# A change to a kernel

A Trainium2 kernel in raw Bass. Each change is traced through the code before it is run; then its result is given, and at the end why.

## The inputs

The reference program's inputs, by name, type and shape:

~~~text
x: float32 [16, 128, 256]
ctx_1024: float32 [16, 128, 256]
fside_BxS2_0: float32 [16, 128]
g_xattn: float32 [1]
g_ffn: float32 [1]
L0_xattn_Wq: float32 [256, 256]
L0_xattn_bq: float32 [256]
L0_xattn_Wk: float32 [256, 256]
L0_xattn_bk: float32 [256]
L0_xattn_Wv: float32 [256, 256]
L0_xattn_bv: float32 [256]
L0_xattn_Wo: float32 [256, 256]
L0_xattn_bo: float32 [256]
L0_xattn_alpha_pos: float32 [16]
L0_xattn_alpha_neg: float32 [16]
L0_xattn_gamma: float32 []
L0_xattn_delta: float32 []
L0_ffn_gate_w: float32 [256, 8]
L0_ffn_gate_b: float32 [8]
L0_ffn_w1: float32 [8, 256, 1024]
L0_ffn_b1: float32 [8, 1024]
L0_ffn_w2: float32 [8, 1024, 256]
L0_ffn_b2: float32 [8, 256]
L0_ffn_ws1: float32 [256, 1024]
L0_ffn_bs1: float32 [1024]
L0_ffn_ws2: float32 [1024, 256]
L0_ffn_bs2: float32 [256]
~~~

## The kernel

This version passes the check below. Parts that the changes do not touch are left out, as marked.

~~~python
import concourse.bass as bass
from concourse import mybir
from contextlib import ExitStack
P = 128
B, T, D = 16, 128, 256
H, HD = 16, 16
E, HID = 8, 1024
N = B * T
DC = D // P
HC = HID // P
R = 4
HR = H // R
# ... lines 13 to 18 left out
TILES = N * TOPK // TR + E - 1
GROUPS = N // 512
CLAMP = 0.2
EPS = 1e-5
ROW = D + 2
WS = 2 * 2 * DC * HID
W_FIRST = 16512
W_LAST = W_FIRST + 2 * (P - 1)
W1H, W1L, W2H, W2L = (k * DC * HID for k in range(4))
EARLY = 4
PIECES = 4 * (1 + E)
NOW = 4 * EARLY
DEEP = 3
# ... lines 32 to 38 stand in the diff
DISPATCH_PIECES_AT = (1, 3)
PIECES_AT = (3, 4, 6, 8)
VECTOR_PIECES = range(NOW + 4, PIECES - 4)
HIGHS_AT = (10, 11, 13, 14, 16, 17, 19, 20, 22, 24, 26, 28)
LOWS_AT = (11, 12, 14, 15, 17, 18, 20, 21, 23, 25, 27, 29)
ROWS_AT = (10, 11, 12, 13, 14, 15, 16, 18, 19, 20, 21, 22)
# ... lines 45 to 50 left out
C_EVEN, C_ODD = 2 * P, 2 * P + 1
C_IOTA = 2 * P + 2
C_TOK = C_IOTA + E
C_PAD = C_TOK + B
C_TILE = C_PAD + TH
C_I32 = C_TILE + TILES
# ... lines 57 to 63 stand in the diff
V_AP, V_AN, V_GAMMA, V_DELTA, V_GX, V_GF = 0, H, 2 * H, 2 * H + 1, 2 * H + 2, 2 * H + 3
V_GB = 2 * H + 4
V_BS2 = V_GB + E
# ... lines 67 to 73 stand in the diff
    with ExitStack() as ctx:
        def sb(name, shape, dt=fp32):
            return ctx.enter_context(nc.sbuf_tensor(name, shape, dt))
        def sem(name):
            return ctx.enter_context(nc.semaphore(name))
        W = sb("W", [P, (1 + E) * WS], bf16)
        xres = sb("xres", [P, (B - 4 + E) * D])
        xT2 = sb("xT2", [P, 2 * DC * N], bf16)
        stage = sb("stage", [P, 2 * HID])
        hbuf = sb("hbuf", [P, DEEP, 512])
        hsplit = sb("hsplit", [P, DEEP, 2, 512], bf16)
        cst = sb("cst", [P, C_N])
        col = sb("col", [P, K_N])
# ... lines 87 to 90 left out
        ident = cst[:, C_ID:C_ID + P]
        top = [EARLY * WS]
        def under(n, dt=fp32):
            size = n * (2 if dt == fp32 else 1)
            at = top[0]
            top[0] += size
            assert top[0] <= (1 + E) * WS
            v = W[:, at:at + size]
# ... lines 99 to 108 stand in the diff
        on = under(D)
        oT = under(2 * DC * T, bf16)
        sc_all = under(R * HR * T)
        pt_all = under(3 * 2 * DC * D, bf16)
        wo_b = under(2 * DC * D, bf16)
        xh2 = under(D)
        lg = under(B * E).rearrange("p (b e) -> p b e", e=E)
        sc = [sc_all[:, r * HR * T:(r + 1) * HR * T] for r in range(R)]
        xh = sc_all[:, 0:4 * D]
        brst = sc_all[:, 4 * D:8 * D]
        pTh = [pt_all[:, 2 * i * HR * T:(2 * i + 1) * HR * T] for i in range(2)]
        pTl = [pt_all[:, (2 * i + 1) * HR * T:(2 * i + 2) * HR * T] for i in range(2)]
        late = W[:, (EARLY - 1) * WS:EARLY * WS].bitcast(fp32)
# ... lines 122 to 128 left out
        def wp_at(k, part):
            if k == 3:
                return wo_b[:, part * DC * D:(part + 1) * DC * D]
            return pt_all[:, (2 * k + part) * DC * D:(2 * k + part + 1) * DC * D]
        def wp_c(k, part, c):
            return wp_at(k, part)[:, c * D:(c + 1) * D]
        def ct_at(g, part, c):
            return ctb[g % 2][:, (part * DC + c) * T4:(part * DC + c + 1) * T4]
        def xT_at(part, c):
            return xTb[:, (part * DC + c) * T4:(part * DC + c + 1) * T4]
        def q_at(part, c):
            return xT2[:, (part * DC + c) * N:(part * DC + c + 1) * N]
        def kz_at(part, e, c):
            at = ((part * 2 + e) * DC + c) * N
            return kz[:, at:at + N]
        def v_at(part):
            return v17[:, part * B * H * VW:(part + 1) * B * H * VW].rearrange("p (b h d) -> p b h d", b=B, h=H)
        def x2_at(part, b):
            return xT2[:, part * DC * N:(part + 1) * DC * N].rearrange("p (c n) -> p c n", c=DC)[:, :, b * T:(b + 1) * T]
# ... lines 148 to 168 left out
        mx = sb("mx", [P, 2, 2 * HR])
        rs = sb("rs", [P, H])
# ... lines 171 to 173 left out
        apn = sb("apn", [P, 2, H])
        aph = sb("aph", [P, H], bf16)
        bs2t = row[:, V_BS2:V_BS2 + D]
        top = [E * WS]
        mx8, ix8f, oh0, oh1, ca0, ca1, offs = (
            under(B * E).rearrange("p (b e) -> p b e", e=E) for k in range(7))
        ix8 = ix8f.bitcast(u32)
        oh, ca = [oh0, oh1], [ca0, ca1]
        upto, shares = (under(E * E).rearrange("p (e f) -> p e f", f=E) for k in range(2))
        tcmp = under(TILES * E).rearrange("p (j e) -> p j e", e=E)
        selm = under(B * E, bf16).rearrange("p (b e) -> p b e", e=E)
        pay = under(4 * TOPK * ROW).rearrange("p (n k d) -> p n k d", n=4, k=TOPK)
# ... lines 186 to 209 left out
        ld_st = [sem(f"ld_st{k}") for k in range(2)]
        pad_ready, pad_written = sem("pad_ready"), sem("pad_written")
        setup_act, setup_dve, setup_pool = sem("setup_act"), sem("setup_dve"), sem("setup_pool")
        ln1_stat, ln1_rstd = sem("ln1_stat"), sem("ln1_rstd")
        converted, converted_v, biased_y = sem("converted"), sem("converted_v"), sem("biased_y")
        w_hi, w_lo, rows_ready, ones_ready = sem("w_hi"), sem("w_lo"), sem("rows_ready"), sem("ones_ready")
        ct_hi, ct_lo, xh_ready = sem("ct_hi"), sem("ct_lo"), sem("xh_ready")
        xT_ps, xT_hi, xT_lo = sem("xT_ps"), sem("xT_hi"), sem("xT_lo")
# ... lines 218 to 225 stand in the diff
                                                        sem("y_ps"), sem("x1_ready"))
        dve_own, pool_own = sem("dve_own"), sem("pool_own")
        ln2_stat, ln2_rstd = sem("ln2_stat"), sem("ln2_rstd")
        xh2_ready, x2T_ps, x2_hi, x2_lo, gate_ps = (sem("xh2_ready"), sem("x2T_ps"), sem("x2_hi"),
                                                    sem("x2_lo"), sem("gate_ps"))
        wd_ready, we_ready, sel_ready, rank_ps, routed = (sem("wd_ready"), sem("we_ready"), sem("sel_ready"),
# ... lines 232 to 243 left out
        conv_hi = sem("conv_hi")
# ... lines 245 to 270 left out
        def piece_converted(eng, m):
            if m in VECTOR_PIECES:
                eng.wait_ge(converted_v, m - VECTOR_PIECES[0] + 1)
            else:
                eng.wait_ge(converted, m + 1 - (len(VECTOR_PIECES) if m > VECTOR_PIECES[0] else 0))
        def piece_at(i, k):
            return i * 2 * DC * HID + k * HID
# ... lines 278 to 281 left out
        def _(sp):
            def load_x(k):
                sp.dma_start(xres[:, k * 4 * D:(k + 1) * 4 * D].rearrange("p (b d) -> p b d", d=D),
                             x[4 * k:4 * k + 4].rearrange("b p d -> p b d")).then_inc(ld_x[k], 16)
            def load_proj(k):
                sp.dma_start(wst_at(k).rearrange("p (c d) -> p c d", d=D),
                             wproj[k].rearrange("(c p) d -> p c d", p=P)).then_inc(ld_wp[k], 16)
            def load_ctx(g):
                if g >= 2:
                    sp.wait_ge(ct_lo, g - 1)
                sp.dma_start(ctf[g % 2].rearrange("p (c t) -> p c t", c=DC),
                             ctxT[:, :, g * T4:(g + 1) * T4].rearrange("c p t -> p c t")).then_inc(ld_ct[g % 2], 16)
            def load_frac(b):
# ... lines 295 to 300 stand in the diff
                    piece_converted(sp, m - 2)
                sp.dma_start(stage[:, k * HID:(k + 1) * HID], wts[m * P:(m + 1) * P, :]).then_inc(ld_st[k], 16)
            def write_pads(j, n):
                for k in range(TH):
                    sp.dma_start(xs_dram.rearrange("(j k p) d -> k p j d", k=TH, p=P)[k][:, j:j + n, :],
                                 padt[:, k:k + 1, :].to_broadcast([P, n, ROW])).then_inc(pad_written, 16)
            sp.dma_start(cst[:], consts).then_inc(ld_cst, 16)
            load_ctx(0)
            load_proj(1)
            sp.dma_start(row[:], rows.to_broadcast([P, V_N])).then_inc(ld_row, 16)
            load_x(0)
            load_proj(2)
            sp.wait_ge(brow_zero, 1)
            sp.dma_start(brst[0:2, :], brow.to_broadcast([2, 4 * D])).then_inc(ld_brow, 16)
# ... lines 315 to 317 left out
            sp.dma_start(col[:], cols).then_inc(ld_col, 16)
            load_frac(0)
            load_frac(1)
            load_proj(3)
            load_x(2)
            load_x(3)
            load_frac(2)
            load_frac(3)
            load_piece(0, 0)
# ... lines 327 to 337 stand in the diff
            for k in range(TH):
                sp.dma_start(out[N + k * P:N + (k + 1) * P, :], padt[:, 0, 0:D]).then_inc(pad_written, 16)
            def store_group(g):
                sp.wait_ge(acc_ready, g + 1)
                sp.dma_start(out[g * 512:(g + 1) * 512, :].rearrange("(t p) d -> p t d", p=P),
# ... lines 343 to 346 left out
            load_pieces(NOW, NOW + 7)
            store_group(0)
            load_pieces(NOW + 7, NOW + 11)
            store_group(1)
            load_pieces(NOW + 11, PIECES - 4)
            for k in range(4):
                sp.wait_ge(dispatched[k], 16 * TOPK * B // 4)
            sp.wait_ge(out_written[0], 16)
            def load_tile(j, par):
                if not first(j, 2):
                    sp.wait_ge(xsT_ps, j - 1)
                sp.dma_start(xs[par].rearrange("p (t d) -> p t d", d=D),
                             xs_dram[bass.ds(j * TR, TR), 0:D].rearrange("(t p) d -> p t d", p=P)).then_inc(xs_in[par], 16)
            load_tile(0, 0)
            load_tile(1, 1)
            sp.dma_start(meta[:], xs_dram.rearrange("(j p) d -> p j d", p=P)[:, :, D:ROW]).then_inc(meta_in, 16)
# ... lines 363 to 366 left out
            sp.wait_ge(out_written[3], 16)
            sp.dma_start(b2f, b2.to_broadcast([P, E * D])).then_inc(ld_b2, 16)
# ... lines 369 to 373 left out
            with sp.Fori(3, TILES // 2) as i:
# ... lines 375 to 378 left out
        def _(pool):
            own = [0]
            def link(ins):
                own[0] += 1
                ins.then_inc(pool_own, 1)
                pool.wait_ge(pool_own, own[0])
            def inverse_deviation(rstd, mv, lo, hi):
                link(nc.gpsimd.tensor_scalar(rstd[:, lo:hi], mv[:, lo:hi, 1], EPS, None, ALU.add))
# ... lines 387 to 392 left out
            def context_low(g):
# ... lines 394 to 396 left out
                nc.gpsimd.tensor_tensor(ctb[g % 2][:, DC * T4:2 * DC * T4], ctf[g % 2], ctb[g % 2][:, 0:DC * T4],
                                        ALU.subtract).then_inc(ct_lo, 1)
            def deviation4(g):
                pool.wait_ge(ln1_stat, 4 * (g + 1))
                link(inverse_deviation(rstd1, mv1, 4 * g, 4 * g + 4))
                link(nc.gpsimd.tensor_tensor(nmr[:, 4 * g:4 * g + 4], mv1[:, 4 * g:4 * g + 4, 0], rstd1[:, 4 * g:4 * g + 4], ALU.mult))
                nc.gpsimd.tensor_scalar(nmr[:, 4 * g:4 * g + 4], nmr[:, 4 * g:4 * g + 4], -1.0, None, ALU.mult).then_inc(ln1_rstd, 1)
            def deviation2(b):
                pool.wait_ge(ln2_stat, b + 1)
                link(inverse_deviation(rstd2, mv2, b, b + 1))
                link(nc.gpsimd.tensor_tensor(nmr2[:, b:b + 1], mv2[:, b:b + 1, 0], rstd2[:, b:b + 1], ALU.mult))
# ... lines 408 to 424 stand in the diff
                pool.wait_ge(conv_hi, 2 * i + k + 1)
                nc.gpsimd.tensor_tensor(lo, stage[:, k * HID:(k + 1) * HID], hi, ALU.subtract).then_inc(converted, 1)
            context_low(0)
            deviation4(0)
            pool.wait_ge(ld_cst, 16)
            nc.gpsimd.tensor_copy(padt[:, :, D + 1:D + 2], cst[:, C_PAD:C_PAD + TH].rearrange("p (k o) -> p k o", o=1)).then_inc(pad_ready, 1)
            nc.gpsimd.memset(v_at(0)[:, :, :, HD:VW], 1.0)
            nc.gpsimd.memset(v_at(1)[:, :, :, HD:VW], 0.0).then_inc(ones_ready, 1)
# ... lines 433 to 453 stand in the diff
            for m in range(POOL_SPLITS):
                if m == 2:
                    deviation2(B - 1)
                pool.wait_ge(sh_hi, m + 1)
                nc.gpsimd.tensor_tensor(hsplit[:, m % DEEP, 1, :], hbuf[:, m % DEEP, :], hsplit[:, m % DEEP, 0, :],
                                        ALU.subtract).then_inc(sh_ready[0], 1)
                if m in POOL_PIECES_AT:
                    q = NOW + POOL_PIECES_AT.index(m)
                    piece_low(q // 2, q % 2)
            pool.wait_ge(pad_written, PADS)
            for b in range(B):
                pool.wait_ge(pay_ready, b + 1)
                for k in range(TOPK):
                    nc.gpsimd.indirect_dma_start(
                        xs_dram, bass.IndirectOffsetOnAxis(place[:, b % 4, k:k + 1], axis=0),
                        pay[:, b % 4, k, :], None).then_inc(dispatched[b % 4], 16)
                if b in DISPATCH_PIECES_AT:
                    q = NOW + 2 + DISPATCH_PIECES_AT.index(b)
                    piece_low(q // 2, q % 2)
            for g in range(GROUPS):
                pool.wait_ge(out_written[g], 16)
            def add_tile(j, par):
                wait_alone(pool, "pool", y_ready, j + 1)
                for t in range(TH):
# ... lines 478 to 480 left out
                    nc.gpsimd.indirect_dma_start(
                        out, bass.IndirectOffsetOnAxis(idu[:, par, t:t + 1], axis=0),
                        ysb[par][t], None, compute_op=ALU.add).then_inc(added[t], 16)
            for j in range(4):
                piece_low((PIECES - 4 + j) // 2, j % 2)
# ... lines 486 to 493 left out
        def _(act):
            def weight_high(k):
                act.wait_ge(ld_wp[k], 16)
                if k == 0:
                    act.wait_ge(setup_dve, 1)
                    nc.scalar.activation(wp_at(k, 0), wst_at(k), ACT.Copy, scale=gs[:, 0:1]).then_inc(w_hi, 1)
                else:
                    nc.scalar.activation(wp_at(k, 0), wst_at(k), ACT.Copy).then_inc(w_hi, 1)
            def context_high(g):
# ... lines 503 to 505 left out
                nc.scalar.activation(ctb[g % 2][:, 0:DC * T4], ctf[g % 2], ACT.Copy).then_inc(ct_hi, 1)
            def keys_high(g, o):
                act.wait_ge(k_ps, DC * g + o + 1)
                for e in range(2):
                    ins = nc.scalar.activation(kz_at(0, e, o)[:, g * T4:(g + 1) * T4], bank[2 + o][:], ACT.Copy,
                                               scale=cst[:, C_EVEN + e:C_EVEN + e + 1])
                ins.then_inc(kz_hi, 1)
            def inputs_high(g, c):
# ... lines 514 to 516 left out
                nc.scalar.activation(xT_at(0, c), bank[c][:], ACT.Copy).then_inc(xT_hi, 1)
            def values_high(g, s):
                act.wait_ge(v_ps, 2 * g + s + 1)
                nc.scalar.activation(v_at(0)[:, 4 * g + 2 * s:4 * g + 2 * s + 2, :, 0:HD],
                                     bank[6 + s][:].rearrange("p (b h d) -> p b h d", b=2, h=H), ACT.Copy).then_inc(v_hi, 1)
            def queries_high(g, o):
                act.wait_ge(q_ps, DC * g + o + 1)
                nc.scalar.activation(q_at(0, o)[:, g * T4:(g + 1) * T4], bank[4 + o][:], ACT.Copy).then_inc(q_hi, 1)
            def piece_high(i, k):
                act.wait_ge(ld_st[k], 16 * i + 16)
                nc.scalar.activation(W[:, piece_at(i, k):piece_at(i, k) + HID], stage[:, k * HID:(k + 1) * HID], ACT.Copy).then_inc(conv_hi, 1)
            def exponent(n):
                act.wait_ge(peak, n + 1)
                for j in range(HR):
                    at = HR * (n % 2) + j
                    ins = nc.scalar.activation(sc[n % R][:, j * T:(j + 1) * T], psS[n % R][:, j * T:(j + 1) * T], ACT.Exp,
                                               scale=-1.0, bias=mx[:, n // 2 % 2, at:at + 1])
                ins.then_inc(probs, 1)
            def probs_high(n):
                act.wait_ge(pt_ps, n + 1)
                nc.scalar.activation(pTh[n % 2], psT[n % 2][:], ACT.Copy).then_inc(pt_hi, 1)
            def outputs_high(b):
# ... lines 539 to 543 left out
                nc.scalar.activation(oT[:, 0:DC * T], psM[:, 0:DC * T], ACT.Copy).then_inc(oT_hi, 1)
            def norm4(g):
# ... lines 546 to 548 left out
                for s in range(4):
                    b = 4 * g + s
                    ins = nc.scalar.activation(xh[:, s * D:(s + 1) * D], xres[:, b * D:(b + 1) * D], ACT.Identity,
                                               scale=rstd1[:, b:b + 1], bias=nmr[:, b:b + 1])
                ins.then_inc(xh_ready, 1)
            def norm2(b):
                act.wait_ge(ln2_rstd, b + 1)
                if b:
                    act.wait_ge(x2T_ps, b)
                nc.scalar.activation(xh2, xres[:, b * D:(b + 1) * D], ACT.Identity,
                                     scale=rstd2[:, b:b + 1], bias=nmr2[:, b:b + 1]).then_inc(xh2_ready, 1)
# ... lines 560 to 570 stand in the diff
            act.wait_ge(ld_row, 16)
            nc.scalar.activation(tgx[:], row[:, V_GX:V_GX + 1], ACT.Tanh).then_inc(setup_act, 1)
            nc.scalar.activation(tgf[:], row[:, V_GF:V_GF + 1], ACT.Tanh).then_inc(setup_act, 1)
            weight_high(0)
            norm4(0)
            weight_high(3)
            context_high(1)
            act.wait_ge(ld_cst, 16)
            for g in range(Q4):
# ... lines 580 to 582 left out
                    inputs_high(g, c)
                if g == 0:
                    act.wait_ge(ones_ready, 1)
                for s in range(2):
                    values_high(g, s)
                if g + 2 < Q4:
# ... lines 589 to 600 stand in the diff
                exponent(2 * u + 1)
# ... lines 602 to 619 stand in the diff
                    inputs2_high(B - 3)
                if m == 1:
                    norm2(B - 2)
                if m == 2:
                    inputs2_high(B - 2)
                if m == 3:
# ... lines 626 to 628 left out
            for m in range(HC * GROUPS):
# ... lines 630 to 633 left out
                nc.scalar.activation(hbuf[:, m % DEEP, :], bank[UP_BANKS[m % DEEP]][:], ACT.Gelu,
                                     bias=col[:, K_BS1 + c:K_BS1 + c + 1]).then_inc(sg_ready, 1)
# ... lines 636 to 638 left out
                nc.scalar.activation(hsplit[:, m % DEEP, 0, :], hbuf[:, m % DEEP, :], ACT.Copy).then_inc(sh_hi, 1)
                last_tokens(m)
                if m in PIECES_AT:
                    q = NOW + PIECES_AT.index(m)
                    piece_high(q // 2, q % 2)
# ... lines 644 to 646 left out
                if m in HIGHS_AT:
                    q = VECTOR_PIECES[HIGHS_AT.index(m)]
                    piece_high(q // 2, q % 2)
            def high_tile(j, par):
# ... lines 651 to 653 left out
                nc.scalar.activation(xsT[par][:, 0:DC * TR], bank[6 + par][:, 0:DC * TR], ACT.Copy).then_inc(xs_hi, 1)
# ... lines 655 to 664 left out
            def body(j, par, more):
# ... lines 666 to 668 left out
                if isinstance(j, int) and j < 4:
                    piece_high((PIECES - 4 + j) // 2, j % 2)
# ... lines 671 to 675 left out
        def _(dve):
            own = [0]
            def link(ins):
                own[0] += 1
                ins.then_inc(dve_own, 1)
                dve.wait_ge(dve_own, own[0])
# ... lines 682 to 686 left out
            def weight_low(k, n):
                dve.wait_ge(w_hi, n + 1)
                if k == 0:
                    nc.vector.scalar_tensor_tensor(wp_at(k, 1), wst_at(k), gs[:, 0:1], wp_at(k, 0), ALU.mult, ALU.subtract).then_inc(w_lo, 1)
                else:
                    nc.vector.tensor_tensor(wp_at(k, 1), wst_at(k), wp_at(k, 0), ALU.subtract).then_inc(w_lo, 1)
            def keys_low(g, o):
                dve.wait_ge(kz_hi, DC * g + o + 1)
                for e in range(2):
                    ins = nc.vector.scalar_tensor_tensor(kz_at(1, e, o)[:, g * T4:(g + 1) * T4], bank[2 + o][:],
# ... lines 697 to 699 left out
            def inputs_low(g, c):
                dve.wait_ge(xT_hi, DC * g + c + 1)
                nc.vector.tensor_tensor(xT_at(1, c), bank[c][:], xT_at(0, c), ALU.subtract).then_inc(xT_lo, 1)
            def values_low(g, s):
                dve.wait_ge(v_hi, 2 * g + s + 1)
                nc.vector.tensor_tensor(v_at(1)[:, 4 * g + 2 * s:4 * g + 2 * s + 2, :, 0:HD],
                                        bank[6 + s][:].rearrange("p (b h d) -> p b h d", b=2, h=H),
                                        v_at(0)[:, 4 * g + 2 * s:4 * g + 2 * s + 2, :, 0:HD], ALU.subtract).then_inc(v_lo, 1)
            def queries_low(g, o):
                dve.wait_ge(q_hi, DC * g + o + 1)
                at = slice(g * T4, (g + 1) * T4)
                nc.vector.tensor_tensor(q_at(1, o)[:, at], bank[4 + o][:], q_at(0, o)[:, at], ALU.subtract).then_inc(q_lo, 1)
            def peaks(u):
                for i in range(2):
                    n = 2 * u + i
                    dve.wait_ge(s_ps, n + 1)
                    nc.vector.tensor_reduce(mx[:, u % 2, HR * i:HR * (i + 1)], psS[n % R][:].rearrange("p (j t) -> p j t", t=T),
                                            AX.X, ALU.min).then_inc(peak, 1)
            def probs_low(n):
                dve.wait_ge(pt_hi, n + 1)
                nc.vector.tensor_tensor(pTl[n % 2], psT[n % 2][:], pTh[n % 2], ALU.subtract).then_inc(pt_lo, 1)
            def output(b):
                dve.wait_ge(pv, R * b + R)
                if b:
                    dve.wait_ge(oT_ps, b)
                po = psO[:, 0:H * VW].rearrange("p (h d) -> p h d", d=VW)
                nc.vector.reciprocal(rs[:].rearrange("p (h o) -> p h o", o=1), po[:, :, HD:VW]).then_inc(rs_done, 1)
                dve.wait_ge(rs_done, b + 1)
                nc.vector.tensor_tensor(on.rearrange("p (h d) -> p h d", d=HD), po[:, :, 0:HD],
                                        rs[:].rearrange("p (h o) -> p h o", o=1).to_broadcast([P, H, HD]), ALU.mult).then_inc(o_ready, 1)
            def outputs_low(b):
# ... lines 731 to 733 left out
                nc.vector.tensor_tensor(oT[:, DC * T:2 * DC * T], psM[:, 0:DC * T], oT[:, 0:DC * T], ALU.subtract).then_inc(oT_lo, 1)
            def residual(b):
                dve.wait_ge(y_ps, b + 1)
                xb = xres[:, b * D:(b + 1) * D]
                nc.vector.scalar_tensor_tensor(xb, psM[:, D:2 * D], tgx[:, 0:1], xb, ALU.mult, ALU.add).then_inc(x1_ready, 1)
# ... lines 739 to 744 left out
            def inputs2_low(b):
                dve.wait_ge(x2_hi, b + 1)
                nc.vector.tensor_tensor(x2_at(1, b), x2_ps(b), x2_at(0, b), ALU.subtract).then_inc(x2_lo, 1)
# ... lines 748 to 768 left out
            def split_gate():
                dve.wait_ge(ld_col, 16)
                gw = col[:, K_GW:K_GW + DC * E].rearrange("p (c e) -> p c e", c=DC)
                link(nc.vector.tensor_copy(gwhl[:, 0], gw))
                nc.vector.tensor_tensor(gwhl[:, 1], gw, gwhl[:, 0], ALU.subtract)
                nc.vector.tensor_copy(upb[:], cst[:, C_UP:C_UP + P])
            def slopes():
                link(nc.vector.tensor_scalar(apn[:, 0, :], row[:, V_AP:V_AP + H], cst[:, C_POS:C_POS + 1], row[:, V_DELTA:V_DELTA + 1],
                                             ALU.mult, ALU.mult))
                link(nc.vector.tensor_scalar(apn[:, 1, :], row[:, V_AN:V_AN + H], cst[:, C_NEG:C_NEG + 1], row[:, V_DELTA:V_DELTA + 1],
                                             ALU.mult, ALU.mult))
# ... lines 780 to 795 stand in the diff
            weight_low(1, 0)
            for b in range(4):
                stats1(b)
            dve.wait_ge(ld_row, 16)
            nc.vector.tensor_scalar(gs[:], row[:, V_GAMMA:V_GAMMA + 1], -HD ** -0.5, None, ALU.mult).then_inc(setup_dve, 1)
            dve.wait_ge(setup_dve, 1)
            dve.wait_ge(ld_brow, 16)
            link(nc.vector.tensor_scalar(brst[:, 0:D], brst[:, 0:D], gs[:, 0:1], None, ALU.mult))
            link(nc.vector.tensor_copy(brows, brst))
            nc.vector.scalar_tensor_tensor(brows, brows, cst[:, C_SECOND:C_SECOND + 1], brst, ALU.mult, ALU.add).then_inc(rows_ready, 1)
# ... lines 806 to 835 left out
            def split_shared(m):
                dve.wait_ge(sh_hi, m + 1)
                nc.vector.tensor_tensor(hsplit[:, m % DEEP, 1, :], hbuf[:, m % DEEP, :], hsplit[:, m % DEEP, 0, :],
                                        ALU.subtract).then_inc(sh_ready[1], 1)
            def choose(lo, hi):
                dve.wait_ge(gate_ps, hi)
                link(nc.vector.tensor_tensor(lg[:, lo:hi], gate_bank(lo)[:, lo * E:hi * E].rearrange("p (b e) -> p b e", e=E),
                                             row[:, V_GB:V_GB + E].rearrange("p (o e) -> p o e", o=1).to_broadcast([P, hi - lo, E]),
                                             ALU.add))
                for b in range(lo, hi):
                    ins = nc.vector.max(mx8[:, b, :], lg[:, b, :])
                link(ins)
# ... lines 848 to 850 left out
            experts = cst[:, C_IOTA:C_IOTA + E]
            nc.vector.tensor_tensor(upto, experts.rearrange("p (e o) -> p e o", o=1).to_broadcast([P, E, E]),
                                    experts.rearrange("p (o f) -> p o f", o=1).to_broadcast([P, E, E]), ALU.is_ge)
            choose(0, EARLY_TOKENS)
            inputs2_low(B - 1)
            link(choose(EARLY_TOKENS, B))
            split_shared(5)
            nc.vector.tensor_tensor(ed[:], mx8[:, :, 1], mx8[:, :, 0], ALU.subtract).then_inc(wd_ready, 1)
            link(nc.vector.tensor_copy(ixf[:], ix8[:, :, 0:TOPK]))
            iota = experts.rearrange("p (o e) -> p o e", o=1).to_broadcast([P, B, E])
            for k in range(TOPK):
                ins = nc.vector.tensor_tensor(oh[k], iota, ixf[:, :, k:k + 1].to_broadcast([P, B, E]), ALU.is_equal)
            link(ins)
            nc.vector.tensor_tensor(selm, oh[0], oh[1], ALU.add).then_inc(sel_ready, 1)
# ... lines 865 to 873 left out
            nc.vector.scalar_tensor_tensor(offs, base[:].rearrange("p (o e) -> p o e", o=1).to_broadcast([P, B, E]), float(TR),
                                           bank[4][:, 0:B * E].rearrange("p (b e) -> p b e", e=E),
                                           ALU.mult, ALU.add).then_inc(ranks_read, 1)
            dve.wait_ge(ranks_read, 1)
            split_shared(7)
            for k in range(TOPK):
                ins = nc.vector.tensor_tensor(ca[k], offs, oh[k], ALU.mult)
# ... lines 881 to 902 left out
            def accumulate(g):
                dve.wait_ge(pay_ready, 4 * (g + 1))
                dve.wait_ge(sd_used, HC * (g + 1))
                for t in range(2):
                    xb = xres[:, (4 * g + 2 * t) * D:(4 * g + 2 * t + 2) * D]
                    ins = nc.vector.scalar_tensor_tensor(xb, bank[2 + 2 * (g % 2) + t][:], tgf[:, 0:1], xb, ALU.mult, ALU.add)
# ... lines 909 to 912 left out
                nc.vector.tensor_tensor(xb, xb, bs2t.rearrange("p (o d) -> p o d", o=1).to_broadcast([P, 4, D]), ALU.add).then_inc(acc_ready, 1)
# ... lines 914 to 925 left out
            for m in range(HC + 2, HC * GROUPS):
# ... lines 927 to 929 left out
                if m in LOWS_AT:
                    q = VECTOR_PIECES[LOWS_AT.index(m)]
                    at = piece_at(q // 2, q % 2)
                    dve.wait_ge(conv_hi, q + 1)
                    nc.vector.tensor_tensor(W[:, at + DC * HID:at + (DC + 1) * HID], stage[:, q % 2 * HID:(q % 2 + 1) * HID],
                                            W[:, at:at + HID], ALU.subtract).then_inc(converted_v, 1)
                if m > HC + 1 and m % HC == 1:
                    accumulate(m // HC - 1)
            def bias_tile(j, par):
# ... lines 939 to 941 left out
                nc.vector.tensor_copy(b1t[:, par, :], col[:, bass.ds(K_B1 + e * HC, HC)]).then_inc(b1_ready, 1)
            def low_tile(j, par):
# ... lines 944 to 946 left out
                nc.vector.tensor_tensor(xsT[par][:, DC * TR:2 * DC * TR], bank[6 + par][:, 0:DC * TR], xsT[par][:, 0:DC * TR],
                                        ALU.subtract).then_inc(xs_lo, 1)
            def split_tile(j, par):
                for q in range(UPS):
# ... lines 951 to 957 left out
                    nc.vector.tensor_tensor(lo, hbuf[:, q, :], hi, ALU.subtract).then_inc(h_ready, 1)
            def weigh(j, par):
# ... lines 960 to 967 left out
                nc.vector.tensor_tensor(both, bank[4 + par][:, 0:TH * D].rearrange("p (t d) -> p t d", d=D),
                                        b2f[:, bass.ds(e * D, D)].rearrange("p (o d) -> p o d", o=1).to_broadcast([P, TH, D]),
                                        ALU.add).then_inc(biased_y, 1)
# ... lines 971 to 992 left out
        def _(pe):
            def mm(o, a, b, start, stop, **kw):
                return nc.tensor.matmul(o, a, b, start=start, stop=stop, **kw)
            PARTS = ((0, 0), (0, 1), (1, 0))
            ones4 = oneb[:].rearrange("p (o t) -> p o t", o=1).to_broadcast([P, 4, T])
# ... lines 998 to 1005 left out
            def project_keys(g):
# ... lines 1007 to 1009 left out
                for o in range(DC):
                    if g:
                        pe.wait_ge(kz_lo, DC * (g - 1) + o + 1)
                    for n, (wpart, xpart) in enumerate(PARTS):
                        for c in range(DC):
                            mm(bank[2 + o][:], wp_c(1, wpart, c)[:, o * P:(o + 1) * P], ct_at(g, xpart, c), n + c == 0, False)
                    if g == 0:
                        pe.wait_ge(rows_ready, 1)
                    mm(bank[2 + o][:].rearrange("p (s t) -> p s t", t=T), brows[:, D + o * P:D + (o + 1) * P], ones4, False, True).then_inc(k_ps, 1)
            def project_values(g):
                if g == 0:
                    pe.wait_ge(w_lo, 2)
                for s in range(4):
# ... lines 1023 to 1025 left out
                    for n, (wpart, xpart) in enumerate(PARTS):
                        for c in range(DC):
                            mm(y, ct_at(g, xpart, c)[:, s * T:(s + 1) * T], wp_c(2, wpart, c), n + c == 0 and s % 2 == 0, False,
                               skip_group_check=True)
                    ins = mm(y, oneb[:], brows[:, 2 * D:3 * D], False, True, skip_group_check=True)
                    if s % 2:
                        ins.then_inc(v_ps, 1)
            def project_queries(g):
# ... lines 1034 to 1036 left out
                for o in range(DC):
                    if g:
                        pe.wait_ge(q_lo, DC * (g - 1) + o + 1)
                    for n, (wpart, xpart) in enumerate(PARTS):
                        for c in range(DC):
                            mm(bank[4 + o][:], wp_c(0, wpart, c)[:, o * P:(o + 1) * P], xT_at(xpart, c), n + c == 0, False)
                    mm(bank[4 + o][:].rearrange("p (s t) -> p s t", t=T), brows[:, o * P:(o + 1) * P], ones4, False, True).then_inc(q_ps, 1)
# ... lines 1044 to 1059 stand in the diff
                    for qpart, kpart in PARTS:
                        for i in range(2):
                            rows32 = slice(32 * (r0 + i), 32 * (r0 + i) + 32)
                            ins = mm(psS[r0 + i][:, j * T:(j + 1) * T], q_at(qpart, c)[rows32, at], kz_at(kpart, e, c)[rows32, at],
                                     False, qpart == 1, skip_group_check=True)
                            if j == HR - 1 and qpart == 1:
                                ins.then_inc(s_ps, 1)
            def turn_probs(n):
# ... lines 1068 to 1070 left out
                for j in range(HR):
                    ins = nc.tensor.transpose(psT[n % 2][:, j * T:(j + 1) * T], sc[n % R][:, j * T:(j + 1) * T], ident)
                ins.then_inc(pt_ps, 1)
            def weigh_values(n):
                b, r = n // R, n % R
# ... lines 1076 to 1078 left out
                for j in range(HR):
                    h = head(r, j)
                    for k, (ppart, vpart) in enumerate(PARTS):
                        p = (pTl if ppart else pTh)[n % 2]
                        ins = mm(psO[:, h * VW:(h + 1) * VW], p[:, j * T:(j + 1) * T], v_at(vpart)[:, b, h, :],
                                 r == 0 and j == 0 and k == 0, k == 2, skip_group_check=True)
# ... lines 1085 to 1092 left out
            def project_o(b):
# ... lines 1094 to 1098 left out
                for n, (opart, wpart) in enumerate(PARTS):
                    for c in range(DC):
                        at = (opart * DC + c) * T
                        mm(psM[:, D:2 * D], oT[:, at:at + T], wp_c(3, wpart, c), n + c == 0, False)
                mm(psM[:, D:2 * D], oneb[:], brows[:, 3 * D:4 * D], False, True).then_inc(y_ps, 1)
# ... lines 1104 to 1121 left out
            pe.wait_ge(slope_ready, 1)
# ... lines 1123 to 1244 left out
            def up_part(j, par, base, q):
# ... lines 1246 to 1253 left out
                for h in range(UC):
                    n = 0
                    for wpart, xpart in ((0, 0), (0, 1), (1, 0)):
                        for c in range(DC):
                            ins = mm(bank[UPS * par + q][:, h * TR:(h + 1) * TR], e_up(base, wpart, c, UC * q + h),
# ... lines 1259 to 1261 left out
            def down_part(j, par, base, q):
# ... lines 1263 to 1270 left out
                for c in range(UC * q, UC * (q + 1)):
                    for hpart, wpart in ((0, 0), (1, 0), (0, 1)):
                        at = (hpart * HC + c) * TR
                        ins = mm(bank[4 + par][:, 0:D], hs[par][:, at:at + P], e_down(base, wpart, c),
                                 c == 0 and hpart == 0 and wpart == 0, c == HC - 1 and wpart == 1, skip_group_check=True)
# ... lines 1276 to 1295 left out
def kernel(**inputs):
    import numpy as np
    import concourse.bacc as bacc
    from concourse.bass_utils import run_bass_kernel_spmd
    def a(name):
        return np.asarray(inputs[name], order="C")
    def chunks(v):
        return v.reshape(-1, P).T
    f = np.float32
    x = a("x")
    ctxT = np.ascontiguousarray(a("ctx_1024").reshape(N, D).T.reshape(DC, P, N))
    frac = np.ascontiguousarray(a("fside_BxS2_0").reshape(1, N))
    wproj = np.stack([a(f"L0_xattn_W{k}").T for k in "qkvo"])
    brow = np.concatenate([a(f"L0_xattn_b{k}") for k in "qkvo"]).reshape(1, 4 * D)
    p = np.arange(P)
    positive = p // KB % 2 == 0
    consts = np.concatenate([
        np.eye(P), p[:, None] < p[None, :],
        np.stack([p % 32 < HD, p % 32 >= HD], 1),
# ... lines 1315 to 1324 stand in the diff
    rows = np.concatenate([
        a("L0_xattn_alpha_pos"), a("L0_xattn_alpha_neg"), a("L0_xattn_gamma").reshape(1),
        a("L0_xattn_delta").reshape(1), a("g_xattn").reshape(1), a("g_ffn").reshape(1),
        a("L0_ffn_gate_b"), a("L0_ffn_bs2")])[None]
    b2 = a("L0_ffn_b2").reshape(1, E * D)
    w1 = np.concatenate([a("L0_ffn_ws1")[None], a("L0_ffn_w1")]).reshape(1 + E, DC, P, HID)
    w2 = np.concatenate([a("L0_ffn_ws2")[None], a("L0_ffn_w2")]).reshape(1 + E, 2, HC // 2, P, D)
    wts = np.concatenate([w1, w2.transpose(0, 1, 3, 2, 4).reshape(1 + E, 2, P, HID)], axis=1).reshape(PIECES * P, HID)
    nc = bacc.Bacc("TRN2", target_bir_lowering=False, num_devices=1)
    arrays, args = {}, []
    for name, v in dict(x=x, ctxT=ctxT, frac=frac, wproj=wproj, brow=brow, consts=consts, cols=cols, rows=rows,
# ... lines 1336 to 1343 stand in the diff
~~~

## The check

Each version is built for the chip and then run in the instruction-level simulator with its race detector on. The run must end, and the outputs must be finite and agree with the reference within bounds. A version can fail by a data race, a semaphore race, a deadlock, NaN or inf, wrong values, a read of memory that it has not written, or a refusal by the build. The simulator fills memory that was never written with NaN and refuses most reads of bytes that still belong to an earlier tile.

## Change 1, to the kernel above

~~~diff
--- before.py
+++ after.py
@@ -32,7 +32,8 @@
 Q4 = B // 4
 T4 = 4 * T
 VW = HD + 1
-KB = 32
+KB = 16
+NB = T // KB
 PAD_TILES = -(-TILES // (PAIRS - 1))
 PADS = 16 * TH * PAIRS
 POOL_PIECES_AT = (2, 3)
@@ -57,7 +58,7 @@
 C_POS, C_NEG, C_TOP, C_LOW, C_FLOOR, C_CEIL, C_SECOND = (C_I32 + KB + k for k in range(7))
 C_N = C_SECOND + 1
 K_FK = 0
-K_BS1 = K_FK + B * (T // KB)
+K_BS1 = K_FK + B
 K_B1 = K_BS1 + HC
 K_GW = K_B1 + E * HC
 K_N = K_GW + DC * E
@@ -67,7 +68,7 @@
 V_N = V_BS2 + D
 def head(r, j):
     return 8 * (j // 2) + 2 * r + j % 2
-def build(nc, x, ctxT, frac, wproj, brow, consts, cols, rows, b2, wts, xs_dram, out):
+def build(nc, x, ctxT, frac, wproj, brow, consts, cols, rows, b2, wts, xs_dram, d_dram, out):
     fp32, bf16 = mybir.dt.float32, mybir.dt.bfloat16
     i32, u32 = mybir.dt.int32, mybir.dt.uint32
     ALU, ACT, AX = mybir.AluOpType, mybir.ActivationFunctionType, mybir.AxisListType
@@ -99,10 +100,11 @@
             return v.bitcast(fp32) if dt == fp32 else v
         kz = under(2 * 2 * DC * N, bf16)
         v17 = under(2 * B * H * VW, bf16)
-        dblk = [under(4 * T, bf16) for _ in range(2)]
-        dx = under(4 * T)
-        dtop = under(4 * T, bf16)
-        cab = [under(H * KB, bf16) for _ in range(2)]
+        dblk = [under(NB * T, bf16) for _ in range(2)]
+        dx = [under(T) for _ in range(2)]
+        dsign = [under(2 * T) for _ in range(2)]
+        dpart = [under(4 * T, bf16) for _ in range(2)]
+        cab = under(H * KB, bf16)
         brows = under(4 * D, bf16)
         tails = hsplit[:].rearrange("p a b n -> p (a b n)")[:, 2 * DC * T4:2 * DC * T4 + 8 * T].bitcast(fp32)
         fr = [tails[:, k * T:(k + 1) * T] for k in range(4)]
@@ -218,8 +220,8 @@
         k_ps, kz_hi, kz_lo = sem("k_ps"), sem("kz_hi"), sem("kz_lo")
         v_ps, v_hi, v_lo = sem("v_ps"), sem("v_hi"), sem("v_lo")
         q_ps, q_hi, q_lo = sem("q_ps"), sem("q_hi"), sem("q_lo")
-        slope_ready, d_ready = sem("slope_ready"), sem("d_ready")
-        d_clipped, d_top = sem("d_clipped"), sem("d_top")
+        slope_ready, d_clipped, d_hi, d_lo = sem("slope_ready"), sem("d_clipped"), sem("d_hi"), sem("d_lo")
+        d_written, ld_d = sem("d_written"), [sem(f"ld_d{k}") for k in range(2)]
         s_ps, peak = sem("s_ps"), sem("peak")
         probs, pt_ps, pt_hi, pt_lo, pv = sem("probs"), sem("pt_ps"), sem("pt_hi"), sem("pt_lo"), sem("pv")
         o_ready, oT_ps, oT_hi, oT_lo, y_ps, x1_ready = (sem("o_ready"), sem("oT_ps"), sem("oT_hi"), sem("oT_lo"),
@@ -295,6 +297,17 @@
                 if b >= 4:
                     sp.wait_ge(d_clipped, b - 3)
                 sp.dma_start(fr[b % 4], frac[:, b * T:(b + 1) * T].to_broadcast([P, T])).then_inc(ld_fr[b % 4], 16)
+            def write_difference(b):
+                sp.wait_ge(d_lo, b + 1)
+                sp.dma_start(d_dram[b].rearrange("s p t -> p s t"),
+                             dpart[b % 2].rearrange("p (s t) -> p s t", t=T)).then_inc(d_written, 16)
+            def load_difference(b, written):
+                sp.wait_ge(d_written, 16 * written)
+                if b >= 2:
+                    sp.wait_ge(s_ps, R * (b - 1))
+                for k in range(2):
+                    sp.dma_start(dblk[b % 2][k * P // 2:(k + 1) * P // 2, :],
+                                 d_dram[b].rearrange("s (k n) t -> (s k) (n t)", n=NB)).then_inc(ld_d[b % 2], 16)
             def load_piece(i, k):
                 m = 2 * i + k
                 if m >= 2:
@@ -327,11 +340,19 @@
             load_piece(0, 1)
             load_ctx(2)
             load_ctx(3)
+            write_difference(0)
+            write_difference(1)
+            load_frac(4)
+            load_frac(5)
+            load_difference(0, 2)
+            load_difference(1, 2)
             sp.wait_ge(pad_ready, 1)
             for b in range(2, B):
-                if b + 2 < B:
-                    load_frac(b + 2)
+                write_difference(b)
+                if b + 4 < B:
+                    load_frac(b + 4)
                 load_piece(b // 2, b % 2)
+                load_difference(b, b + 1)
                 if b % 2:
                     at = (b // 2 - 1) * PAD_TILES
                     write_pads(at, min(PAD_TILES, TILES - at))
@@ -408,17 +429,19 @@
                 nc.gpsimd.tensor_scalar(nmr2[:, b:b + 1], nmr2[:, b:b + 1], -1.0, None, ALU.mult).then_inc(ln2_rstd, 1)
             def clip(b):
                 pool.wait_ge(ld_fr[b % 4], 16 * (b // 4 + 1))
-                fk = col[:, K_FK + 4 * b:K_FK + 4 * b + 4].rearrange("p (k o) -> p k o", o=1).to_broadcast([P, 4, T])
-                fq = fr[b % 4].rearrange("p (o t) -> p o t", o=1).to_broadcast([P, 4, T])
-                if b >= 1:
-                    pool.wait_ge(d_ready, b)
-                link(nc.gpsimd.tensor_tensor(dx.rearrange("p (k t) -> p k t", k=4), fk, fq, ALU.subtract))
-                nc.gpsimd.tensor_scalar(dx, dx, cst[:, C_FLOOR:C_FLOOR + 1], cst[:, C_CEIL:C_CEIL + 1], ALU.max, ALU.min).then_inc(d_clipped, 1)
+                if b >= 2:
+                    pool.wait_ge(d_hi, b - 1)
+                link(nc.gpsimd.tensor_scalar(dx[b % 2], fr[b % 4], col[:, K_FK + b:K_FK + b + 1], None, ALU.subtract))
+                nc.gpsimd.tensor_scalar(dsign[b % 2][:, 0:T], dx[b % 2], -CLAMP, 0.0, ALU.max, ALU.min)
+                nc.gpsimd.tensor_scalar(dsign[b % 2][:, T:2 * T], dx[b % 2], 0.0, CLAMP, ALU.max, ALU.min).then_inc(d_clipped, 1)
             def split_difference(b):
-                pool.wait_ge(d_top, b + 1)
-                if b >= 2:
-                    pool.wait_ge(s_ps, R * (b - 1))
-                nc.gpsimd.tensor_tensor(dblk[b % 2], dx, dtop, ALU.subtract).then_inc(d_ready, 1)
+                pool.wait_ge(d_hi, b + 1)
+                nc.gpsimd.tensor_tensor(dpart[b % 2][:, 2 * T:4 * T], dsign[b % 2], dpart[b % 2][:, 0:2 * T], ALU.subtract).then_inc(d_lo, 1)
+            def piece(i, k):
+                m = 2 * i + k
+                pool.wait_ge(ld_st[k], 16 * i + 16)
+                nc.gpsimd.tensor_copy(W[:, piece_at(i, k):piece_at(i, k) + HID], stage[:, k * HID:(k + 1) * HID]).then_inc(conv_hi, 1)
+                piece_low(i, k)
             def piece_low(i, k):
                 hi = W[:, bass.ds(piece_at(i, k), HID)]
                 lo = W[:, bass.ds(piece_at(i, k) + DC * HID, HID)]
@@ -433,21 +456,29 @@
             context_low(1)
             deviation4(1)
             pool.wait_ge(ld_col, 16)
+            clip(0)
+            clip(1)
             context_low(2)
             deviation4(2)
-            clip(0)
+            split_difference(0)
+            split_difference(1)
+            clip(2)
+            clip(3)
             context_low(3)
             deviation4(3)
-            split_difference(0)
-            clip(1)
+            split_difference(2)
+            split_difference(3)
+            clip(4)
+            clip(5)
+            split_difference(4)
             pool.wait_ge(setup_act, 2)
             nc.gpsimd.tensor_scalar(bs2t, row[:, V_BS2:V_BS2 + D], tgf[:, 0:1], None, ALU.mult).then_inc(setup_pool, 1)
             for b in range(B):
-                if b + 1 < B:
-                    split_difference(b + 1)
-                if b + 2 < B:
-                    clip(b + 2)
-                piece_low(b // 2, b % 2)
+                if b + 5 < B:
+                    split_difference(b + 5)
+                if b + 6 < B:
+                    clip(b + 6)
+                piece(b // 2, b % 2)
                 if b >= 2:
                     deviation2(b - 2)
             deviation2(B - 2)
@@ -560,11 +591,11 @@
             def inputs2_high(b):
                 act.wait_ge(x2T_ps, b + 1)
                 nc.scalar.activation(x2_at(0, b), x2_ps(b), ACT.Copy).then_inc(x2_hi, 1)
-            def top_part(b):
+            def difference_high(b):
                 act.wait_ge(d_clipped, b + 1)
-                if b:
-                    act.wait_ge(d_ready, b)
-                nc.scalar.activation(dtop, dx, ACT.Copy, scale=cst[:, C_LOW:C_LOW + 1]).then_inc(d_top, 1)
+                if b >= 2:
+                    act.wait_ge(d_written, 16 * (b - 1))
+                nc.scalar.activation(dpart[b % 2][:, 0:2 * T], dsign[b % 2], ACT.Copy).then_inc(d_hi, 1)
             weight_high(1)
             context_high(0)
             weight_high(2)
@@ -589,12 +620,12 @@
                     context_high(g + 2)
                 if g + 1 < Q4:
                     norm4(g + 1)
-                else:
-                    top_part(0)
+                if g >= 1:
+                    difference_high(2 * g - 2)
+                    difference_high(2 * g - 1)
                 for o in range(DC):
                     queries_high(g, o)
             act.wait_ge(ld_col, 16)
-            top_part(1)
             for u in range(2 * B):
                 b = u // 2
                 exponent(2 * u)
@@ -602,18 +633,18 @@
                 probs_high(2 * u)
                 probs_high(2 * u + 1)
                 if u % 2 == 0:
-                    piece_high(b // 2, b % 2)
+                    if b + 6 < B:
+                        difference_high(b + 6)
                     if b >= 3:
                         norm2(b - 3)
                 else:
-                    if b + 2 < B:
-                        top_part(b + 2)
                     if b >= 1:
                         outputs_high(b - 1)
                     if b >= 3:
                         inputs2_high(b - 3)
             norm2(B - 3)
             act.wait_ge(pad_written, PADS)
+            act.wait_ge(converted, NOW)
             def last_tokens(m):
                 if m == 0:
                     outputs_high(B - 1)
@@ -780,16 +811,15 @@
                 link(nc.vector.tensor_tensor(apn[:, 0, :], apn[:, 0, :], apn[:, 1, :], ALU.add))
                 link(nc.vector.tensor_copy(aph[:], apn[:, 0, :]))
                 link(nc.vector.tensor_tensor(apn[:, 1, :], apn[:, 0, :], aph[:], ALU.subtract))
-                link(nc.vector.tensor_scalar(apn[:, 1, :], apn[:, 1, :], cst[:, C_TOP:C_TOP + 1], None, ALU.mult))
-                for part in range(2):
-                    src = aph[:] if part == 0 else apn[:, 1, :]
-                    for r in range(R):
-                        for c in range(DC):
-                            ins = nc.vector.tensor_tensor(
-                                cab[part][:, (r * HR + 2 * c) * KB:(r * HR + 2 * c + 2) * KB].rearrange("p (e k) -> p e k", k=KB),
-                                cst[:, C_I32:C_I32 + KB].rearrange("p (o k) -> p o k", o=1).to_broadcast([P, 2, KB]),
-                                src[:, 8 * c + 2 * r:8 * c + 2 * r + 2].rearrange("p (e o) -> p e o", o=1).to_broadcast([P, 2, KB]),
-                                ALU.mult)
+                link(nc.vector.tensor_scalar(apn[:, 1, :], apn[:, 1, :], cst[:, C_LOW:C_LOW + 1], None, ALU.mult))
+                link(nc.vector.scalar_tensor_tensor(apn[:, 0, :], aph[:], cst[:, C_TOP:C_TOP + 1], apn[:, 1, :], ALU.mult, ALU.add))
+                for r in range(R):
+                    for c in range(DC):
+                        ins = nc.vector.tensor_tensor(
+                            cab[:, (r * HR + 2 * c) * KB:(r * HR + 2 * c + 2) * KB].rearrange("p (e k) -> p e k", k=KB),
+                            cst[:, C_I32:C_I32 + KB].rearrange("p (o k) -> p o k", o=1).to_broadcast([P, 2, KB]),
+                            apn[:, 0, 8 * c + 2 * r:8 * c + 2 * r + 2].rearrange("p (e o) -> p e o", o=1).to_broadcast([P, 2, KB]),
+                            ALU.mult)
                 ins.then_inc(slope_ready, 1)
             dve.wait_ge(ld_cst, 16)
             nc.vector.memset(oneb[:], 1.0)
@@ -1044,16 +1074,15 @@
             def scores(u):
                 b, r0 = u // 2, 2 * (u % 2)
                 if u % 2 == 0:
-                    pe.wait_ge(d_ready, b + 1)
+                    pe.wait_ge(ld_d[b % 2], 32 * (b // 2 + 1))
                 for i in range(2):
                     if u >= 2:
                         pe.wait_ge(probs, 2 * (u - 2) + i + 1)
                     s = psS[r0 + i][:].rearrange("p (j k) -> p j k", j=HR)
-                    for part in range(2):
-                        for k in range(4):
-                            mm(s[:, :, k * KB:(k + 1) * KB], dblk[b % 2][:, k * T:(k + 1) * T],
-                               cab[part][:, (r0 + i) * HR * KB:(r0 + i + 1) * HR * KB].rearrange("p (j k) -> p j k", j=HR),
-                               part == 0 and k == 0, False, skip_group_check=True)
+                    for k in range(NB):
+                        mm(s[:, :, k * KB:(k + 1) * KB], dblk[b % 2][:, k * T:(k + 1) * T],
+                           cab[:, (r0 + i) * HR * KB:(r0 + i + 1) * HR * KB].rearrange("p (j k) -> p j k", j=HR),
+                           k == 0, False, skip_group_check=True)
                 at = slice(b * T, (b + 1) * T)
                 for j in range(HR):
                     c, e = j // 2, j % 2
@@ -1315,10 +1344,10 @@
         np.tile(np.arange(E), (P, 1)), p[:, None] + T * np.arange(B)[None], N + p[:, None] + P * np.arange(TH)[None],
         np.tile(np.arange(TILES), (P, 1)),
         p[:, None] % KB == np.arange(KB),
-        np.stack([-1.0 * positive, -1.0 * ~positive, p < P // 2, p >= P // 2,
+        np.stack([positive, ~positive, p < P // 2, p >= P // 2,
                   np.where(positive, 0, -CLAMP), np.where(positive, CLAMP, 0), -1.0 * (p == 1)], 1)], axis=1).astype(f)
     cols = np.concatenate([
-        a("fside_BxS2_0").reshape(B, T // KB, KB).transpose(2, 0, 1).reshape(1, KB, B * (T // KB)).repeat(P // KB, 0).reshape(P, B * (T // KB)),
+        a("fside_BxS2_0").reshape(B, NB, KB).transpose(2, 1, 0).reshape(P, B),
         chunks(a("L0_ffn_bs1")),
         a("L0_ffn_b1").reshape(E, HC, P).transpose(2, 0, 1).reshape(P, E * HC),
         a("L0_ffn_gate_w").reshape(DC, P, E).transpose(1, 0, 2).reshape(P, DC * E)], axis=1)
@@ -1336,8 +1365,9 @@
                         b2=b2, wts=wts).items():
         arrays[name] = np.ascontiguousarray(v)
         args.append(nc.dram_tensor(name, v.shape, mybir.dt.from_np(v.dtype), kind="ExternalInput").ap())
+    d_dram = nc.dram_tensor("d_dram", (B, 4, P, T), mybir.dt.bfloat16).ap()
     xs_dram = nc.dram_tensor("xs_dram", (TILES * TR, ROW), mybir.dt.float32).ap()
     out = nc.dram_tensor("out", (N + TR, D), mybir.dt.float32, kind="ExternalOutput").ap()
-    build(nc, *args, xs_dram, out)
+    build(nc, *args, xs_dram, d_dram, out)
     r = run_bass_kernel_spmd(nc, [arrays], core_ids=[0])
     return r.results[0]["out"][:N].reshape(B, T, D)
~~~

### Trace

1. The diff, hunk by hunk.
 - Constants: `KB` 32→16, `NB = 8`. `K_FK` takes B = 16 columns instead of 64.
 - `build` gains `d_dram`, bf16 (16, 4, 128, 128).
 - Memory: `dblk` 2×1024 bf16, `dx` 2×128 fp32, `dsign` 2×256 fp32, `dpart` 2×512 bf16, one `cab` of 256 bf16. `dtop` goes.
 - Semaphores: `d_ready` and `d_top` go. `d_hi`, `d_lo`, `d_written` and `ld_d[2]` come.
 - SP gains `write_difference` and `load_difference`, and its loop is reordered.
 - Pool gets new `clip`, `split_difference` and `piece`, and a new issue order.
 - Act: `top_part` becomes `difference_high`, `piece_high` leaves the attention loop, and a wait on `converted` is added.
 - DVE builds one mixed `cab`. PE `scores` uses 8 matmuls per bank instead of 2×4.
 - Host: signs of `positive`, layout of `cols`, and the DRAM tensor.

2. Space under W. Before, in bf16 units: `dblk` 2×512, `dx` 1024, `dtop` 512, `cab` 2×512, total 3584. After: `dblk` 2048, `dx` 512, `dsign` 1024, `dpart` 1024, `cab` 256, total 4864. Growth is 2560 bytes. For the visible `under` calls: `kz` 16384, `v17` 2·16·16·17 = 8704, these 4864, `brows` 1024, `on` 512, `oT` 512, `sc_all` 4·4·128·2 = 4096, `pt_all` 3072, `wo_b` 512, `xh2` 512, `lg` 256. The sum is 40448 units. The room is (1+E)·WS − EARLY·WS = 5·4096 = 20480 if DC·HID is 1024.

3. Correction to step 2: DC·HID = 2·1024 = 2048, so WS = 4·2048 = 8192 and the room is 5·8192 = 40960. The visible sum 40448 fits by 512 units. Some lines of this region are left out, so the total has that one gap. It does not contradict the assertion.

4. Do the new layouts agree? `dpart` column blocks s = 0..3 are high-negative, high-positive, low-negative, low-positive. `d_dram[b]` is s, p, t. The load groups (s k) for `n=NB`, so the key index is p = k·8 + n with k = 0..15. The row in `dblk` is s·16 + k and the free index is n·128 + t. That gives 64 rows for each of the two DMAs, and both halves hold the same data.
 The matching `cols` must subtract key p of batch b. `reshape(B, NB, KB).transpose(2, 1, 0).reshape(P, B)` puts token n·16 + k at partition k·8 + n. Partition k·8 + n is stored to `dblk` row k, block n, and `scores` writes columns n·16 + k through `cst[:, C_I32...]`, whose row p selects p % 16. The permutation closes correctly.

5. Signs and parts. `dx` is now frac minus key, so the sign moved into the subtraction. Rows 0–15 of `dblk` hold the negative part and rows 16–31 the positive, while `positive` is true for p // 16 even. Old `dx` was key minus query, multiplied by −1.0 in `C_POS`; clamping to [0, CLAMP] for positive rows matches negated `dx` in [−CLAMP, 0]. So −alpha·max(old, 0) equals alpha·min(new, 0). The signs agree. Slopes use high on rows p < 64 and low on the rest, which gives the full product over duplicated rows.

6. Operand rules for the new matmuls: 128 rows contracted, output `s[:, :, k*16:(k+1)*16]` is 4×16 columns in one bank, and start is set only at k == 0. The Trainium skill's PSUM page says the first matmul's flag clears the bits of the whole bank and later flagless writes overwrite clear columns. Disjoint blocks come out right, and the q·k matmuls accumulate on top.

7. `conv_hi` now has two producers: Pool for pieces 0..15, then Act for 16 onward. Could a wait mix them? Act executes `act.wait_ge(converted, NOW)`, 16, before any later `piece_high`. Pool has raised `conv_hi` to 16 by then, so that line closes it.

8. `d_written` is one semaphore. SP issues `write_difference(0)` and then `write_difference(1)` with only `sp.wait_ge(d_lo, 2)` between, so both stores may be in flight. Act's `difference_high(2)` waits for `16 * (b - 1)` = 16 and then overwrites `dpart[0]`, which store 0 reads. Can store 1's increments help reach 16? The DMA page of the Trainium skill says that two DMAs in flight sharing one semaphore can fill a partial count before the first has landed. Nothing visible prevents it here. For b = 3 the wait is 32, the full total. Later stores are each separated by `load_difference(b, b+1)`, which waits for 16·(b+1). This is a possible semaphore race at one place.

9. `ld_d[b%2]`: two DMAs of 16 each and PE waits for 32·(b//2+1). The next load of that parity waits for `s_ps` ≥ 4·(b−1), after the scores of b−2 that waited for the earlier pair. This closes.

10. Progress through the first trips. Pool: clip 0, 1, `context_low(2)`, `deviation4(2)`, split 0, 1, clip 2, 3, `context_low(3)`, `deviation4(3)`, split 2, 3, clip 4, 5, split 4. Act: `difference_high` 0, 1 at g = 1; 2, 3 at g = 2; 4, 5 at g = 3.
 - High 0, 1 need `d_clipped` 1 and 2, which are met. Splits 0, 1 raise `d_lo` to 2, and SP stores 0 and 1.
 - High 2 waits for 16 and high 3 for 32, both met. Clips 4, 5 need `load_frac(4)` and `load_frac(5)`, issued after store 1.
 - High 4 waits for `d_written` 48. SP passes `pad_ready`, enters b = 2 and issues `write_difference(2)` once `d_lo` is 3, so 48 is met.
 - High 5 waits for 16·4 = 64, so it needs `write_difference(3)`.

11. When does SP reach `write_difference(3)`? In trip b = 2, after store 2, SP runs `load_frac(6)` (needs `d_clipped` 3, met) and `load_piece(1, 0)`. There m = 2, so `piece_converted(sp, 0)` waits for `converted` ≥ 1. Piece 0 is not in `VECTOR_PIECES` (20..31). `converted` is raised in `piece_low`, whose first call now comes from `piece(0, 0)` in Pool's loop at b = 0.

12. What stands before `piece(0, 0)` on Pool? `if b + 5 < B: split_difference(b + 5)`, that is `split_difference(5)`, which does `pool.wait_ge(d_hi, 6)`. The sixth `d_hi` increment is `difference_high(5)`, which waits for 64. The cycle is: Act high 5 waits for SP's store 3; SP waits in `load_piece(1, 0)` for `converted` 1; Pool waits in split 5 for `d_hi` 6 from Act. Each engine reads its stream in order, so no schedule escapes.

13. Can anything else break it? Only `write_difference` raises `d_written`, and stores 0, 1, 2 give 48. No other printed line converts piece 0 before this point; Act's call to `piece_high` in the loop is removed and never raised `converted`. Even past that piece, `load_difference(2, 3)` waits for `s_ps` ≥ 4 before store 3. That would need the scores of batch 0 while Act still holds back `queries_high(3, o)` behind high 5.

14. Weighing. The cycle Act–SP–Pool is closed by printed lines on every schedule: 64 wanted, 48 available. The shared `d_written` at 16 comes earlier in time, but it depends on overlap and on how the detector treats two stores of one queue. The values and layouts traced agree. The forecast is a hang, with the semaphore race as the second candidate.

Verdict before the run: it deadlocks (chance of passing: 3 in 100).

### Result

The version failed with a semaphore race.

~~~text
SemaphoreRace: Activation (I-1019) waits for semaphore $155 d_written >= 16, which can be met by SP (I-78) (incremented it to 16) and also by SP (I-80) (incremented it to 32): on hardware the wait may pass after either.
~~~

## Trying a fix

Step 8 found it: Act's wait for `d_written` at 16 counts store 0 (I-78), but store 1 (I-80) may be in flight beside it. Each store must wait for all earlier ones. Steps 10 to 13 found a cycle behind it, so the stores must also run two batches ahead of the loads.

~~~diff
--- before.py
+++ after.py
@@ -300,4 +300,6 @@
             def write_difference(b):
                 sp.wait_ge(d_lo, b + 1)
+                if b:
+                    sp.wait_ge(d_written, 16 * b)
                 sp.dma_start(d_dram[b].rearrange("s p t -> p s t"),
                              dpart[b % 2].rearrange("p (s t) -> p s t", t=T)).then_inc(d_written, 16)
@@ -347,7 +349,10 @@
             load_difference(0, 2)
             load_difference(1, 2)
+            write_difference(2)
+            write_difference(3)
             sp.wait_ge(pad_ready, 1)
             for b in range(2, B):
-                write_difference(b)
+                if b + 2 < B:
+                    write_difference(b + 2)
                 if b + 4 < B:
                     load_frac(b + 4)
~~~

Each later increment of `d_written` now follows the counted ones. Stores 2 and 3 precede `load_piece(1, 0)` and `load_difference(2, 3)`, so high 5 gets its 64. In the loop, `difference_high(b + 6)` needs store b + 4, issued in SP's trip b + 2, whose preceding load needs only scores through batch b - 1. No space or semaphore is added. The risk is the left-out PE and DVE order, or a later fault of the moved pieces; passing is likelier than not. Chance of passing: 75 in 100.

The patched version passed the check.

The run confirms that the two hunks together remove the reported race and that the run ends (no chip run); neither was tested alone. The patch cures the fault but adds more order than needed, giving up the overlap of two stores. "Each store must wait for all earlier ones" is too strong: one counter per slot also serves. "the stores must also run two batches ahead" is unproven: no run tried another distance.

## Why change 1 failed

For a wait for at least a count, an increment it did not count is safe if ordered after the wait or after the counted increments; store 1's had neither order. The Trainium skill's DMA page asks for one semaphore per in-flight slot. Before the change there was no `dpart`, and no DMA read the split difference: `d_ready`, raised by Pool, let Act reuse `dtop`.

For the hang, the rule is that in-order engines whose waits form a cycle all stop. Before the change `top_part` waited for no store by SP, so this cycle could not arise. A chip could be harmed by the race too: `dpart[0]` may change under a DMA that is still reading it. No chip run shows it.

The trace in hindsight. Step 8 found the exact pair, but called it "a possible semaphore race". Step 14 then ranked it below the hang because it "depends on overlap". The check asks whether an order rules the overlap out, and no printed wait keeps store 1 back until store 0 completes, so the objection fails. `difference_high(2)` also stands before `difference_high(5)` in Act's stream, so the race is met before the hang of steps 11 to 13.

That hang follows from the printed lines, but no run reported it. Step 13's further obstacle, that the scores of batch 0 are held back with `queries_high(3, o)`, rests on PE lines that are left out; the cycle does not need it. The patched version lacks it, because `write_difference(3)` now precedes the loop and `load_piece(1, 0)`, and later stores run two batches ahead.

Step 2 miscounted `wo_b = under(2 * DC * D, bf16)`: it is 1024 units, not 512. The visible sum is 40960, exactly the room, so step 3's 512 spare units do not exist; the assertion allows equality.

To carry over. When several DMAs share a completion semaphore, check each wait for a partial count: if a DMA that the wait does not count can be issued before the counted ones complete, give each slot its own semaphore or hold the next DMA back. Rank such a wait by its place in the stream, ahead of a hang that only later instructions reach.
